# A change to a kernel

A Trainium2 kernel in raw Bass. Each change is traced through the code before it is run; then its result is given, and at the end why.

## The inputs

From the reference program:

~~~python
kernel_name = 'mk_conv_seq_d1_conv_nhwc64_3f3014'
_drawn_inputs = setup_inputs
def setup_inputs(seed: int = 0):
    np.random.seed(seed)
    _w = jnp.asarray
    def _rec_inputs():
        import jax
        import jax.numpy as jnp
        _gk = jax.random.key(seed)
        x = -8.161e-05 + 0.9999 * jax.random.normal(jax.random.fold_in(_gk, 1), (8, 512, 207, 64), jnp.float32)
        return x
    x = _rec_inputs()
    def _L0_conv_setup():
        import jax, jax.numpy as jnp
        import numpy as np
        from jax import lax
        _DEC_LO = np.array([-0.010597401784997278, 0.032883011666982945, 0.030841381835986965, -0.18703481171888114, -0.02798376941698385, 0.6308807679295904, 0.7148465705525415, 0.23037781330885523], dtype=np.float32)
        _DEC_HI = np.array([-0.23037781330885523, 0.7148465705525415, -0.6308807679295904, -0.02798376941698385, 0.18703481171888114, 0.030841381835986965, -0.032883011666982945, -0.010597401784997278], dtype=np.float32)
        _L = 8
        _LEVEL = 3
        _ANA_K = jnp.asarray(np.stack([_DEC_LO[::-1].copy(), _DEC_HI[::-1].copy()]))[:, None, :]
        _SYN_K = jnp.asarray(np.stack([_DEC_LO, _DEC_HI]))[None, :, :]
        def _dwt(sig):
            out = lax.conv_general_dilated(sig[:, None, :], _ANA_K, (2,), [(_L - 2, _L - 1)], dimension_numbers=('NCH', 'OIH', 'NCH'))
            return (out[:, 0], out[:, 1])
        def _idwt(ca, cd):
            lhs = jnp.stack([ca, cd], axis=1)
            out = lax.conv_general_dilated(lhs, _SYN_K, (1,), [(1, 1)], lhs_dilation=(2,), dimension_numbers=('NCH', 'OIH', 'NCH'))
            return out[:, 0]
        key = jax.random.key(seed)
        ks = jax.random.split(key, 4)
        B, T, N, D = (8, 512, 207, 64)
        x = jax.random.normal(ks[0], (B, T, N, D), dtype=jnp.float32)
        component_weights = jax.random.normal(ks[1], (_LEVEL + 1, 1, 1, D, 1), dtype=jnp.float32) * 0.2
        proj_w = jax.random.normal(ks[2], (D, D), dtype=jnp.float32) * (1.0 / np.sqrt(D).astype(np.float32))
        proj_b = jax.random.normal(ks[3], (D,), dtype=jnp.float32) * 0.01
        return {'x': x, 'component_weights': component_weights, 'proj_w': proj_w, 'proj_b': proj_b}
    _L0_conv_all = _L0_conv_setup()
    _L0_conv_in = {k: v for k, v in _L0_conv_all.items() if k in ('component_weights', 'proj_w', 'proj_b', )}
    del _L0_conv_all
    return {
        "x": x,
        "L0_conv_component_weights": _L0_conv_in["component_weights"],
        "L0_conv_proj_w": _L0_conv_in["proj_w"],
        "L0_conv_proj_b": _L0_conv_in["proj_b"],
    }
def setup_inputs(seed=0):
    import zlib
    import numpy as np
    out = dict(_drawn_inputs(seed))
    spreads = {}
    factors = {'L0_conv_proj_b': 4.73}
    for name, (base, spread) in spreads.items():
        noise = np.random.default_rng([zlib.crc32(name.encode()), seed]).standard_normal(out[name].shape)
        drawn = base * np.exp(spread * noise) if base else spread * noise
        out[name] = jnp.asarray(drawn.astype(out[name].dtype))
    for name, factor in factors.items():
        out[name] = (out[name] * factor).astype(out[name].dtype)
    return out
~~~

## The kernel

This version passes the check below.

~~~python
import concourse.bass as bass
from concourse import mybir
from contextlib import ExitStack
import numpy as np
BATCH, TIME, NODES, CHANNELS = 8, 512, 207, 64
LEVELS = 3
COMPONENTS = LEVELS + 1
PERIOD = 2 ** LEVELS
WINDOW = 128
WINDOWS = TIME // WINDOW
STEP = WINDOW // PERIOD
CORE = [STEP, STEP, 2 * STEP, 4 * STEP]
HALO = [6, 6, 5, 3]
HALO_COLS = sum(HALO)
COLS = WINDOW + HALO_COLS
QUAD = 32
PART_WINDOWS = 2
PARTS = WINDOWS // PART_WINDOWS
PART_COLS = PART_WINDOWS * WINDOW + HALO_COLS
SEAM = PART_WINDOWS * WINDOW
PAIR = 2 * CHANNELS
PAIRS = 4
GROUP = PAIRS * PAIR
TILES = WINDOWS + 1
EDGE = WINDOWS
SLOTS = 4
SLOT_NODES = 18
SLOT_PAIRS = SLOT_NODES // 2
SLOT = SLOT_NODES * CHANNELS
SLOTS_ALL = BATCH * NODES // SLOT_NODES
TURNS = SLOTS_ALL // SLOTS
GROUPS = SLOTS * SLOT_PAIRS // PAIRS
COEF_SETS = 3
DEC_LO = np.array([-0.010597401784997278, 0.032883011666982945, 0.030841381835986965, -0.18703481171888114,
                   -0.02798376941698385, 0.6308807679295904, 0.7148465705525415, 0.23037781330885523], np.float32)
DEC_HI = np.array([-0.23037781330885523, 0.7148465705525415, -0.6308807679295904, -0.02798376941698385,
                   0.18703481171888114, 0.030841381835986965, -0.032883011666982945, -0.010597401784997278],
                  np.float32)
def level_matrices(n):
    taps = len(DEC_LO)
    m = (n + 2 * taps - 3 - taps) // 2 + 1
    ana = np.zeros((2, m, n))
    syn = np.zeros((2, n, m))
    for f, h in enumerate((DEC_LO, DEC_HI)):
        for k in range(m):
            for j in range(taps):
                t = 2 * k + j - (taps - 2)
                if 0 <= t < n:
                    ana[f, k, t] = h[taps - 1 - j]
        for t in range(n):
            for j in range(taps):
                q = t + j - 1
                if q >= 0 and q % 2 == 0 and q // 2 < m:
                    syn[f, t, q // 2] = h[j]
    return ana, syn
def column_layout():
    cols = []
    for lo, hi in (([0] * 4, HALO), (HALO, CORE), (CORE, [c + h for c, h in zip(CORE, HALO)])):
        for i in range(COMPONENTS):
            cols += [(i, k) for k in range(lo[i], hi[i])]
    return cols
def window_matrices():
    n, to_parent, from_parent = TIME, np.eye(TIME), np.eye(TIME)
    analysis, synthesis = [], []
    for _ in range(LEVELS):
        ana, syn = level_matrices(n)
        analysis.insert(0, ana[1] @ to_parent)
        synthesis.insert(0, from_parent @ syn[1])
        to_parent, from_parent = ana[0] @ to_parent, from_parent @ syn[0]
        n = ana.shape[1]
    analysis.insert(0, to_parent)
    synthesis.insert(0, from_parent)
    t0 = WINDOW
    a = np.zeros((WINDOW, COLS), np.float32)
    s = np.zeros((COLS, WINDOW), np.float32)
    for c, (i, k) in enumerate(column_layout()):
        a[:, c] = analysis[i][CORE[i] + k, t0:t0 + WINDOW]
        s[c, :] = synthesis[i][t0:t0 + WINDOW, CORE[i] + k]
    edge = np.zeros((WINDOWS, QUAD, WINDOW), np.float32)
    edge[:, 0:HALO_COLS, :] = s[WINDOW:COLS, :]
    return a, np.ascontiguousarray(s[0:WINDOW]), edge.reshape(WINDOWS * QUAD, WINDOW)
BANK = [[(g + w) % 2 for w in range(TILES)] for g in range(GROUPS)]
BANK[GROUPS - 1] = [0, 1, 1, 0, 1]
def tile_before(g, w):
    order = [b for banks in BANK for b in banks]
    n = g * TILES + w
    back = 1
    while order[(n - back) % len(order)] != order[n]:
        back += 1
    return back
def wavelet_mix(nc, x, comp_w, w_t, bias, analysis_m, synthesis_m, edge_m, out):
    fp32 = mybir.dt.float32
    fp32r = mybir.dt.float32r
    ALU = mybir.AluOpType
    ACT = mybir.ActivationFunctionType
    ENG = mybir.EngineType
    def by_window(ap):
        return ap.rearrange("b (w p) n d -> b p w (n d)", p=WINDOW)
    x_view, out_view = by_window(x), by_window(out)
    with ExitStack() as ctx:
        def sb(name, shape, dtype=fp32):
            return ctx.enter_context(nc.sbuf_tensor(name, shape, dtype))
        def pb(name, shape):
            return ctx.enter_context(nc.psum_tensor(name, shape, fp32))
        def sem(name):
            return ctx.enter_context(nc.semaphore(name))
        x_sb = sb("x_sb", [WINDOW, WINDOWS, SLOTS * SLOT])
        analysis_sb = sb("analysis_sb", [WINDOW, COLS])
        synthesis_sb = sb("synthesis_sb", [WINDOW, WINDOW])
        synthesis_hi = sb("synthesis_hi", [WINDOW, WINDOW], fp32r)
        synthesis_lo = sb("synthesis_lo", [WINDOW, WINDOW], fp32r)
        edge_sb = sb("edge_sb", [WINDOWS * QUAD, WINDOW])
        edge_hi = sb("edge_hi", [WINDOWS * QUAD, WINDOW], fp32r)
        edge_lo = sb("edge_lo", [WINDOWS * QUAD, WINDOW], fp32r)
        w_sb = sb("w_sb", [PAIR, PAIR])
        comp_sb = sb("comp_sb", [PAIR, COMPONENTS])
        scale_sb = sb("scale_sb", [PAIR, PARTS, PART_COLS])
        bias_sb = sb("bias_sb", [WINDOW, GROUP])
        coefs_sb = sb("coefs_sb", [PAIR, COEF_SETS * PAIRS, PARTS * PART_COLS])
        edge_cols = sb("edge_cols", [PAIR, COEF_SETS * PAIRS, WINDOWS, QUAD])
        proj_hi = [sb(f"proj_hi{w}", [128, GROUP], fp32r) for w in range(TILES)]
        proj_lo = [sb(f"proj_lo{w}", [128, GROUP], fp32r) for w in range(TILES)]
        coefs_ps = pb("coefs_ps", [PAIR, PARTS, 512])
        proj_ps = [pb(f"proj_ps{i}", [128, GROUP]) for i in range(2)]
        synth_ps = pb("synth_ps", [WINDOW, WINDOWS, GROUP])
        cleared = sem("cleared")
        padded = sem("padded")
        analysis_loaded = sem("analysis_loaded")
        comp_loaded = sem("comp_loaded")
        w_loaded = sem("w_loaded")
        bias_loaded = sem("bias_loaded")
        consts_loaded = sem("consts_loaded")
        scale_built = sem("scale_built")
        hi_built = sem("hi_built")
        lo_built = sem("lo_built")
        first_loaded = [sem(f"first_loaded{i}") for i in range(3)]
        loaded = [sem(f"loaded{s}") for s in range(SLOTS)]
        stored = [sem(f"stored{s}") for s in range(SLOTS)]
        analysed = sem("analysed")
        scaled = sem("scaled")
        seamed = sem("seamed")
        projected = sem("projected")
        hi_copied = sem("hi_copied")
        lo_copied = sem("lo_copied")
        synthesised = sem("synthesised")
        completed = sem("completed")
        biased = sem("biased")
        summed = sem("summed")
        SLOT_DMAS = 2
        FIRST_NODES = [0, 4, 10, SLOT_NODES]
        def coefs_of(g, p):
            return coefs_sb[:, (g % COEF_SETS) * PAIRS + p, :]
        def edges_of(g, p):
            return edge_cols[:, (g % COEF_SETS) * PAIRS + p, :, :]
        def window_cols(w):
            at = (w // PART_WINDOWS) * PART_COLS + (w % PART_WINDOWS) * WINDOW
            return slice(at, at + WINDOW)
        block = ctx.enter_context(nc.Block())
        @block.sync
        def _(sp):
            def slot_views(k, view, first=0, last=SLOT_NODES):
                s = k % SLOTS
                node = k * SLOT_NODES + first
                end = k * SLOT_NODES + last
                parts = []
                while node < end:
                    b, n = node // NODES, node % NODES
                    count = min(end - node, NODES - n)
                    at = s * SLOT + (node - k * SLOT_NODES) * CHANNELS
                    parts.append((view[b, :, :, n * CHANNELS:(n + count) * CHANNELS],
                                  x_sb[:, :, at:at + count * CHANNELS]))
                    node += count
                return parts
            def halves(parts):
                if len(parts) == SLOT_DMAS:
                    return parts
                (dram, slot), = parts
                return [(dram[:, 0:2, :], slot[:, 0:2, :]), (dram[:, 2:4, :], slot[:, 2:4, :])]
            def load_slot(k):
                for dram, slot in halves(slot_views(k, x_view)):
                    sp.dma_start(slot, dram).then_inc(loaded[k % SLOTS], 16)
            def store_slot(k):
                for dram, slot in halves(slot_views(k, out_view)):
                    sp.dma_start(dram, slot).then_inc(stored[k % SLOTS], 16)
            for i in range(3):
                (dram, slot), = slot_views(0, x_view, FIRST_NODES[i], FIRST_NODES[i + 1])
                sp.dma_start(slot, dram).then_inc(first_loaded[i], 16)
            sp.wait_ge(consts_loaded, 16 * 2)
            for k in range(1, SLOTS - 1):
                load_slot(k)
            for k in range(SLOTS_ALL):
                turn, s = k // SLOTS, k % SLOTS
                groups = turn * GROUPS + -(-(s + 1) * SLOT_PAIRS // PAIRS)
                sp.wait_ge(summed, groups * WINDOWS)
                store_slot(k)
                ahead = k + SLOTS - 1
                if ahead < SLOTS_ALL:
                    if k > 0:
                        before = k - 1
                        sp.wait_ge(stored[before % SLOTS], (before // SLOTS + 1) * 16 * SLOT_DMAS)
                    load_slot(ahead)
            for s in range(SLOTS):
                sp.wait_ge(stored[s], TURNS * 16 * SLOT_DMAS)
        @block.gpsimd
        def _(pool):
            nc.gpsimd.memset(edge_cols[:, :, :, HALO_COLS:QUAD], 0.0).then_inc(padded, 1)
            pool.wait_ge(comp_loaded, 2 * 16)
            for part in range(PARTS):
                at = 0
                for lo, hi, reps in (([0] * COMPONENTS, HALO, PART_WINDOWS + 1), (HALO, CORE, PART_WINDOWS)):
                    for i in range(COMPONENTS):
                        n = hi[i] - lo[i]
                        for r in range(reps):
                            c = r * WINDOW + at
                            last = nc.gpsimd.tensor_copy(scale_sb[:, part, c:c + n],
                                                         comp_sb[:, i:i + 1].to_broadcast([PAIR, n]))
                        at += n
            last.then_inc(scale_built, 1)
            pool.wait_ge(bias_loaded, 16)
            def add_seam(turn, g, p):
                done = (turn * GROUPS + g) * PAIRS + p
                coefs = coefs_of(g, p)
                halo, own = coefs[:, SEAM:SEAM + HALO_COLS], coefs[:, PART_COLS:PART_COLS + HALO_COLS]
                pool.wait_ge(scaled, done + 1)
                nc.gpsimd.tensor_tensor(edges_of(g, p)[:, 1, 0:HALO_COLS], halo, own, ALU.add)
                nc.gpsimd.tensor_copy(edges_of(g, p)[:, 0, 0:HALO_COLS], coefs[:, WINDOW:WINDOW + HALO_COLS])
                nc.gpsimd.tensor_copy(edges_of(g, p)[:, 2:4, 0:HALO_COLS],
                                      bass.AP(coefs.tensor, coefs.offset + PART_COLS + WINDOW,
                                              [coefs.ap[0], (WINDOW, 2), (1, HALO_COLS)]))
                nc.gpsimd.tensor_tensor(own, halo, own, ALU.add).then_inc(seamed, 1)
            def add_bias(turn, g, w):
                pool.wait_ge(analysed, (turn * GROUPS + g + 1) * PAIRS)
                cols = x_sb[:, w, g * GROUP:(g + 1) * GROUP]
                nc.gpsimd.tensor_tensor(cols, cols, bias_sb[:, :], ALU.add).then_inc(biased, 1)
            def turn_of(turn, last=False):
                for g in range(GROUPS):
                    def seam_ahead(p):
                        if g + 1 < GROUPS:
                            add_seam(turn, g + 1, p)
                        elif not last:
                            add_seam(turn + 1, 0, p)
                    for w in range(WINDOWS):
                        add_bias(turn, g, w)
                        seam_ahead(w)
            for p in range(PAIRS):
                add_seam(0, 0, p)
            turn_of(0)
            with nc.Fori(1, TURNS - 1, engines=(ENG.Pool,), hint_back_edge=True) as turn:
                turn_of(turn)
            turn_of(TURNS - 1, last=True)
        @block.tensor
        def _(pe):
            pe.wait_ge(analysis_loaded, 16)
            def analyse(turn, g, p, first):
                done = (turn * GROUPS + g) * PAIRS + p
                local = g * PAIRS + p
                slot = local // SLOT_PAIRS
                if first and slot == 0:
                    for i in range(3):
                        if 2 * local == FIRST_NODES[i]:
                            pe.wait_ge(first_loaded[i], 16)
                elif local % SLOT_PAIRS == 0:
                    before = 0 if slot == 0 else 16 * SLOT_DMAS
                    pe.wait_ge(loaded[slot], turn * (16 * SLOT_DMAS) + before)
                if not (first and local == 0):
                    pe.wait_ge(scaled, done)
                for w in range(WINDOWS):
                    at = (w % PART_WINDOWS) * WINDOW
                    mm = nc.tensor.matmul(coefs_ps[:, w // PART_WINDOWS, at:at + COLS],
                                          x_sb[:, w, local * PAIR:(local + 1) * PAIR], analysis_sb[:, :],
                                          start=w % PART_WINDOWS == 0, stop=w % PART_WINDOWS == PART_WINDOWS - 1,
                                          skip_group_check=True)
                mm.then_inc(analysed, 1)
            def project(turn, g, w, first):
                group = turn * GROUPS + g
                back = tile_before(g, w)
                if not (first and g * TILES + w - back < 0):
                    pe.wait_ge(lo_copied, group * TILES + (w + 1 - back))
                ps = proj_ps[BANK[g][w]]
                for p in range(PAIRS):
                    if w == 0:
                        pe.wait_ge(scaled, group * PAIRS + (p + 1))
                    elif w == PART_WINDOWS:
                        pe.wait_ge(seamed, group * PAIRS + (p + 1))
                    if w == EDGE:
                        coefs = edges_of(g, p).rearrange("c v k -> c (v k)")
                    else:
                        coefs = coefs_of(g, p)[:, window_cols(w)]
                    mm = nc.tensor.matmul(ps[:, p * PAIR:(p + 1) * PAIR], coefs, w_sb[:, :], start=True, stop=True)
                mm.then_inc(projected, 1)
            def synthesise(turn, g, w, first):
                group = turn * GROUPS + g
                pe.wait_ge(lo_copied, group * TILES + (w + 1))
                if not (first and g == 0):
                    pe.wait_ge(summed, group * WINDOWS + (w + 1 - WINDOWS))
                rec = synth_ps[:, w, :]
                nc.tensor.matmul(rec, synthesis_lo[:, :], proj_hi[w][:, :], start=True, stop=False)
                nc.tensor.matmul(rec, synthesis_hi[:, :], proj_lo[w][:, :], start=False, stop=False)
                nc.tensor.matmul(rec, synthesis_hi[:, :], proj_hi[w][:, :], start=False,
                                 stop=False).then_inc(synthesised, 1)
            def synthesise_edges(turn, g):
                group = turn * GROUPS + g
                pe.wait_ge(lo_copied, group * TILES + TILES)
                for step, (weight, moving) in enumerate(((edge_lo, proj_hi), (edge_hi, proj_lo), (edge_hi, proj_hi))):
                    for w in range(WINDOWS):
                        quad = slice(w * QUAD, (w + 1) * QUAD)
                        mm = nc.tensor.matmul(synth_ps[:, w, :], weight[quad, :], moving[EDGE][quad, :],
                                              start=False, stop=step == 2)
                        if step == 2:
                            mm.then_inc(completed, 1)
            def turn_of(turn, first=False, last=False):
                for g in range(GROUPS):
                    def analyse_ahead(p):
                        if g + 1 < GROUPS:
                            analyse(turn, g + 1, p, first)
                        elif not last:
                            analyse(turn + 1, 0, p, False)
                    def synthesise_behind(w):
                        if g > 0:
                            synthesise(turn, g - 1, w, first)
                        elif not first:
                            synthesise(turn - 1, GROUPS - 1, w, False)
                    def edges_behind():
                        if g > 0:
                            synthesise_edges(turn, g - 1)
                        elif not first:
                            synthesise_edges(turn - 1, GROUPS - 1)
                    project(turn, g, 0, first)
                    synthesise_behind(2)
                    analyse_ahead(0)
                    project(turn, g, 1, first)
                    synthesise_behind(3)
                    analyse_ahead(1)
                    edges_behind()
                    project(turn, g, 2, first)
                    analyse_ahead(2)
                    synthesise(turn, g, 0, first)
                    project(turn, g, 3, first)
                    analyse_ahead(3)
                    synthesise(turn, g, 1, first)
                    project(turn, g, EDGE, first)
            for p in range(PAIRS):
                analyse(0, 0, p, True)
            pe.wait_ge(w_loaded, 2 * 16)
            pe.wait_ge(padded, 1)
            pe.wait_ge(lo_built, 2)
            turn_of(0, first=True)
            with nc.Fori(1, TURNS - 1, engines=(ENG.PE,), hint_back_edge=True) as turn:
                turn_of(turn)
            turn_of(TURNS - 1, last=True)
            for w in (2, 3):
                synthesise(TURNS - 1, GROUPS - 1, w, False)
            synthesise_edges(TURNS - 1, GROUPS - 1)
        @block.scalar
        def _(act):
            halves = [slice(side * CHANNELS, (side + 1) * CHANNELS) for side in range(2)]
            for half in halves:
                act.dma_start(comp_sb[half, :], comp_w).then_inc(comp_loaded, 16)
            act.dma_start(analysis_sb[:, :], analysis_m).then_inc(analysis_loaded, 16)
            act.wait_ge(cleared, 1)
            for half in halves:
                act.dma_start(w_sb[half, half], w_t).then_inc(w_loaded, 16)
            act.dma_start(synthesis_sb[:, :], synthesis_m).then_inc(consts_loaded, 16)
            act.dma_start(edge_sb[:, :], edge_m).then_inc(consts_loaded, 16)
            act.dma_start(bias_sb[:, :], bias).then_inc(bias_loaded, 16)
            act.wait_ge(consts_loaded, 16 * 2)
            nc.scalar.activation(synthesis_hi[:, :], synthesis_sb[:, :], ACT.Copy).then_inc(hi_built, 1)
            nc.scalar.activation(edge_hi[:, :], edge_sb[:, :], ACT.Copy).then_inc(hi_built, 1)
            def turn_of(turn, first=False):
                for g in range(GROUPS):
                    for w in range(TILES):
                        group = turn * GROUPS + g
                        act.wait_ge(projected, group * TILES + (w + 1))
                        if not (first and g == 0):
                            if w == EDGE:
                                act.wait_ge(completed, group * WINDOWS)
                            else:
                                act.wait_ge(synthesised, group * WINDOWS + (w + 1 - WINDOWS))
                        nc.scalar.activation(proj_hi[w][:, :], proj_ps[BANK[g][w]][:, :],
                                             ACT.Copy).then_inc(hi_copied, 1)
            turn_of(0, first=True)
            with nc.Fori(1, TURNS, engines=(ENG.Activation,), hint_back_edge=True) as turn:
                turn_of(turn)
        @block.vector
        def _(dve):
            nc.vector.memset(w_sb[:, :], 0.0).then_inc(cleared, 1)
            dve.wait_ge(scale_built, 1)
            def scale_pair(turn, g, p, first):
                group = turn * GROUPS + g
                dve.wait_ge(analysed, group * PAIRS + (p + 1))
                if p == 0 and not (first and g < COEF_SETS):
                    dve.wait_ge(projected, (group - COEF_SETS + 1) * TILES)
                nc.vector.tensor_tensor(coefs_of(g, p).rearrange("c (two k) -> c two k", two=PARTS)[:, :, 0:PART_COLS],
                                        coefs_ps[:, :, 0:PART_COLS], scale_sb[:, :, :],
                                        ALU.mult).then_inc(scaled, 1)
            def split_low(turn, g, w):
                dve.wait_ge(hi_copied, (turn * GROUPS + g) * TILES + (w + 1))
                nc.vector.tensor_tensor(proj_lo[w][:, :], proj_ps[BANK[g][w]][:, :],
                                        proj_hi[w][:, :].bitcast(fp32), ALU.subtract).then_inc(lo_copied, 1)
            def add_window(turn, g, w):
                group = turn * GROUPS + g
                dve.wait_ge(completed, group * WINDOWS + (w + 1))
                dve.wait_ge(biased, group * WINDOWS + (w + 1))
                cols = x_sb[:, w, g * GROUP:(g + 1) * GROUP]
                nc.vector.tensor_tensor(cols, synth_ps[:, w, :], cols, ALU.add).then_inc(summed, 1)
            def turn_of(turn, first=False, last=False):
                for g in range(GROUPS):
                    def scale_ahead(p):
                        if g + 1 < GROUPS:
                            scale_pair(turn, g + 1, p, first)
                        elif not last:
                            scale_pair(turn + 1, 0, p, False)
                    def add_behind(w):
                        if g > 0:
                            add_window(turn, g - 1, w)
                        elif not first:
                            add_window(turn - 1, GROUPS - 1, w)
                    def edge_behind():
                        if g > 0:
                            split_low(turn, g - 1, EDGE)
                        elif not first:
                            split_low(turn - 1, GROUPS - 1, EDGE)
                    edge_behind()
                    split_low(turn, g, 0)
                    scale_ahead(0)
                    split_low(turn, g, 1)
                    scale_ahead(1)
                    add_behind(0)
                    add_behind(1)
                    split_low(turn, g, 2)
                    scale_ahead(2)
                    add_behind(2)
                    split_low(turn, g, 3)
                    scale_ahead(3)
                    add_behind(3)
            for p in range(PAIRS):
                scale_pair(0, 0, p, True)
            dve.wait_ge(hi_built, 2)
            nc.vector.tensor_tensor(synthesis_lo[:, :], synthesis_sb[:, :], synthesis_hi[:, :].bitcast(fp32),
                                    ALU.subtract).then_inc(lo_built, 1)
            nc.vector.tensor_tensor(edge_lo[:, :], edge_sb[:, :], edge_hi[:, :].bitcast(fp32),
                                    ALU.subtract).then_inc(lo_built, 1)
            turn_of(0, first=True)
            with nc.Fori(1, TURNS - 1, engines=(ENG.DVE,), hint_back_edge=True) as turn:
                turn_of(turn)
            turn_of(TURNS - 1, last=True)
            split_low(TURNS - 1, GROUPS - 1, EDGE)
            for w in range(WINDOWS):
                add_window(TURNS - 1, GROUPS - 1, w)
def kernel(x, L0_conv_component_weights, L0_conv_proj_w, L0_conv_proj_b):
    import concourse.bacc as bacc
    from concourse.bass_utils import run_bass_kernel_spmd
    analysis_m, synthesis_m, edge_m = window_matrices()
    arrays = {
        "x": np.ascontiguousarray(x),
        "comp_w": np.ascontiguousarray(np.asarray(L0_conv_component_weights).reshape(COMPONENTS, CHANNELS).T),
        "w_t": np.ascontiguousarray(np.asarray(L0_conv_proj_w).T),
        "bias": np.tile(np.asarray(L0_conv_proj_b).reshape(1, CHANNELS), (WINDOW, 2 * PAIRS)),
        "analysis_m": analysis_m,
        "synthesis_m": synthesis_m,
        "edge_m": edge_m,
    }
    nc = bacc.Bacc("TRN2", target_bir_lowering=False, num_devices=1)
    args = [nc.dram_tensor(name, a.shape, mybir.dt.from_np(a.dtype), kind="ExternalInput").ap()
            for name, a in arrays.items()]
    out = nc.dram_tensor("out", (BATCH, TIME, NODES, CHANNELS), mybir.dt.float32, kind="ExternalOutput").ap()
    wavelet_mix(nc, *args, out)
    result = run_bass_kernel_spmd(nc, [arrays], core_ids=[0])
    return result.results[0]["out"]
~~~

## The check

Each version is built for the chip and then run in the instruction-level simulator with its race detector on. The run must end, and the outputs must be finite and agree with the reference within bounds. A version can fail by a data race, a semaphore race, a deadlock, NaN or inf, wrong values, a read of memory that it has not written, or a refusal by the build. The simulator fills memory that was never written with NaN and refuses most reads of bytes that still belong to an earlier tile.

## Change 1, to the kernel above

~~~diff
--- before.py
+++ after.py
@@ -1,6 +1,7 @@
 import concourse.bass as bass
 from concourse import mybir
 from contextlib import ExitStack
+import itertools
 import numpy as np
 BATCH, TIME, NODES, CHANNELS = 8, 512, 207, 64
 LEVELS = 3
@@ -21,8 +22,10 @@
 PAIR = 2 * CHANNELS
 PAIRS = 4
 GROUP = PAIRS * PAIR
-TILES = WINDOWS + 1
-EDGE = WINDOWS
+TAIL = WINDOWS
+TILE_ORDER = [0, 1, 2, TAIL, 3]
+TILES = len(TILE_ORDER)
+TAIL_QUAD = 2
 SLOTS = 4
 SLOT_NODES = 18
 SLOT_PAIRS = SLOT_NODES // 2
@@ -36,6 +39,15 @@
 DEC_HI = np.array([-0.23037781330885523, 0.7148465705525415, -0.6308807679295904, -0.02798376941698385,
                    0.18703481171888114, 0.030841381835986965, -0.032883011666982945, -0.010597401784997278],
                   np.float32)
+FIRST, REST = list(range(HALO_COLS)), list(range(HALO_COLS, WINDOW))
+OWN = [FIRST + REST, REST[0:QUAD] + FIRST + REST[QUAD:], REST + FIRST]
+ORDERS = len(OWN)
+ORDER_OF = [0, 0, 1, 2]
+AT = [0, WINDOW, WINDOW, 0]
+OWN_AT = [0, WINDOW, WINDOW + HALO_COLS, HALO_COLS]
+EDGE_QUAD = [0, 1, 3, TAIL_QUAD]
+EDGE_ROW = [0, 0, QUAD - HALO_COLS, 0]
+SEAM_OWN = PART_COLS + OWN_AT[2] + QUAD
 def level_matrices(n):
     taps = len(DEC_LO)
     m = (n + 2 * taps - 3 - taps) // 2 + 1
@@ -76,18 +88,32 @@
     for c, (i, k) in enumerate(column_layout()):
         a[:, c] = analysis[i][CORE[i] + k, t0:t0 + WINDOW]
         s[c, :] = synthesis[i][t0:t0 + WINDOW, CORE[i] + k]
+    halo = a[:, WINDOW:COLS]
+    a = [np.concatenate([a[:, 0:WINDOW], halo], 1)] + [np.concatenate([halo, a[:, OWN[v]]], 1) for v in (1, 2)]
     edge = np.zeros((WINDOWS, QUAD, WINDOW), np.float32)
-    edge[:, 0:HALO_COLS, :] = s[WINDOW:COLS, :]
-    return a, np.ascontiguousarray(s[0:WINDOW]), edge.reshape(WINDOWS * QUAD, WINDOW)
-BANK = [[(g + w) % 2 for w in range(TILES)] for g in range(GROUPS)]
-BANK[GROUPS - 1] = [0, 1, 1, 0, 1]
-def tile_before(g, w):
+    for w in range(WINDOWS):
+        edge[EDGE_QUAD[w], EDGE_ROW[w]:EDGE_ROW[w] + HALO_COLS, :] = s[WINDOW:COLS, :]
+    return (np.concatenate(a, 1), np.concatenate([s[OWN[v]] for v in range(ORDERS)], 1),
+            edge.reshape(WINDOWS * QUAD, WINDOW))
+BANK = [[(g + i) % 2 for i in range(TILES)] for g in range(GROUPS)]
+def tile_before(g, i):
     order = [b for banks in BANK for b in banks]
-    n = g * TILES + w
+    n = g * TILES + i
     back = 1
-    while order[(n - back) % len(order)] != order[n]:
+    while order[n - back] != order[n]:
         back += 1
-    return back
+    return (n - back) // TILES, TILE_ORDER[(n - back) % TILES]
+def component_runs(part):
+    of = [i for i, _ in column_layout()]
+    if part == 0:
+        cols = of[0:WINDOW] + of
+    else:
+        cols = of[WINDOW:COLS] + [of[c] for c in OWN[ORDER_OF[3]]] + [of[c] for c in OWN[ORDER_OF[2]]]
+    first = 0
+    for i, run in itertools.groupby(cols):
+        n = len(list(run))
+        yield first, n, i
+        first += n
 def wavelet_mix(nc, x, comp_w, w_t, bias, analysis_m, synthesis_m, edge_m, out):
     fp32 = mybir.dt.float32
     fp32r = mybir.dt.float32r
@@ -105,10 +131,10 @@
         def sem(name):
             return ctx.enter_context(nc.semaphore(name))
         x_sb = sb("x_sb", [WINDOW, WINDOWS, SLOTS * SLOT])
-        analysis_sb = sb("analysis_sb", [WINDOW, COLS])
-        synthesis_sb = sb("synthesis_sb", [WINDOW, WINDOW])
-        synthesis_hi = sb("synthesis_hi", [WINDOW, WINDOW], fp32r)
-        synthesis_lo = sb("synthesis_lo", [WINDOW, WINDOW], fp32r)
+        analysis_sb = sb("analysis_sb", [WINDOW, ORDERS, COLS])
+        synthesis_sb = sb("synthesis_sb", [WINDOW, ORDERS, WINDOW])
+        synthesis_hi = sb("synthesis_hi", [WINDOW, ORDERS, WINDOW], fp32r)
+        synthesis_lo = sb("synthesis_lo", [WINDOW, ORDERS, WINDOW], fp32r)
         edge_sb = sb("edge_sb", [WINDOWS * QUAD, WINDOW])
         edge_hi = sb("edge_hi", [WINDOWS * QUAD, WINDOW], fp32r)
         edge_lo = sb("edge_lo", [WINDOWS * QUAD, WINDOW], fp32r)
@@ -117,14 +143,15 @@
         scale_sb = sb("scale_sb", [PAIR, PARTS, PART_COLS])
         bias_sb = sb("bias_sb", [WINDOW, GROUP])
         coefs_sb = sb("coefs_sb", [PAIR, COEF_SETS * PAIRS, PARTS * PART_COLS])
-        edge_cols = sb("edge_cols", [PAIR, COEF_SETS * PAIRS, WINDOWS, QUAD])
-        proj_hi = [sb(f"proj_hi{w}", [128, GROUP], fp32r) for w in range(TILES)]
-        proj_lo = [sb(f"proj_lo{w}", [128, GROUP], fp32r) for w in range(TILES)]
+        proj_hi = [sb(f"proj_hi{w}", [128, GROUP], fp32r) for w in range(WINDOWS)]
+        proj_lo = [sb(f"proj_lo{w}", [128, GROUP], fp32r) for w in range(WINDOWS)]
+        tail_sb = sb("tail_sb", [128, GROUP])
+        tail_hi = sb("tail_hi", [128, GROUP], fp32r)
+        tail_lo = sb("tail_lo", [128, GROUP], fp32r)
         coefs_ps = pb("coefs_ps", [PAIR, PARTS, 512])
         proj_ps = [pb(f"proj_ps{i}", [128, GROUP]) for i in range(2)]
         synth_ps = pb("synth_ps", [WINDOW, WINDOWS, GROUP])
         cleared = sem("cleared")
-        padded = sem("padded")
         analysis_loaded = sem("analysis_loaded")
         comp_loaded = sem("comp_loaded")
         w_loaded = sem("w_loaded")
@@ -142,6 +169,9 @@
         projected = sem("projected")
         hi_copied = sem("hi_copied")
         lo_copied = sem("lo_copied")
+        turned = sem("turned")
+        tail_hi_copied = sem("tail_hi_copied")
+        tail_lo_copied = sem("tail_lo_copied")
         synthesised = sem("synthesised")
         completed = sem("completed")
         biased = sem("biased")
@@ -150,11 +180,12 @@
         FIRST_NODES = [0, 4, 10, SLOT_NODES]
         def coefs_of(g, p):
             return coefs_sb[:, (g % COEF_SETS) * PAIRS + p, :]
-        def edges_of(g, p):
-            return edge_cols[:, (g % COEF_SETS) * PAIRS + p, :, :]
-        def window_cols(w):
-            at = (w // PART_WINDOWS) * PART_COLS + (w % PART_WINDOWS) * WINDOW
+        def own_cols(w):
+            at = (w // PART_WINDOWS) * PART_COLS + OWN_AT[w]
             return slice(at, at + WINDOW)
+        def quad(q):
+            return slice(q * QUAD, (q + 1) * QUAD)
+        tail_rows = quad(TAIL_QUAD)
         block = ctx.enter_context(nc.Block())
         @block.sync
         def _(sp):
@@ -203,31 +234,25 @@
                 sp.wait_ge(stored[s], TURNS * 16 * SLOT_DMAS)
         @block.gpsimd
         def _(pool):
-            nc.gpsimd.memset(edge_cols[:, :, :, HALO_COLS:QUAD], 0.0).then_inc(padded, 1)
             pool.wait_ge(comp_loaded, 2 * 16)
             for part in range(PARTS):
-                at = 0
-                for lo, hi, reps in (([0] * COMPONENTS, HALO, PART_WINDOWS + 1), (HALO, CORE, PART_WINDOWS)):
-                    for i in range(COMPONENTS):
-                        n = hi[i] - lo[i]
-                        for r in range(reps):
-                            c = r * WINDOW + at
-                            last = nc.gpsimd.tensor_copy(scale_sb[:, part, c:c + n],
-                                                         comp_sb[:, i:i + 1].to_broadcast([PAIR, n]))
-                        at += n
+                for c, n, i in component_runs(part):
+                    last = nc.gpsimd.tensor_copy(scale_sb[:, part, c:c + n],
+                                                 comp_sb[:, i:i + 1].to_broadcast([PAIR, n]))
             last.then_inc(scale_built, 1)
             pool.wait_ge(bias_loaded, 16)
             def add_seam(turn, g, p):
                 done = (turn * GROUPS + g) * PAIRS + p
                 coefs = coefs_of(g, p)
-                halo, own = coefs[:, SEAM:SEAM + HALO_COLS], coefs[:, PART_COLS:PART_COLS + HALO_COLS]
+                halo, own = coefs[:, SEAM:SEAM + HALO_COLS], coefs[:, SEAM_OWN:SEAM_OWN + HALO_COLS]
                 pool.wait_ge(scaled, done + 1)
-                nc.gpsimd.tensor_tensor(edges_of(g, p)[:, 1, 0:HALO_COLS], halo, own, ALU.add)
-                nc.gpsimd.tensor_copy(edges_of(g, p)[:, 0, 0:HALO_COLS], coefs[:, WINDOW:WINDOW + HALO_COLS])
-                nc.gpsimd.tensor_copy(edges_of(g, p)[:, 2:4, 0:HALO_COLS],
-                                      bass.AP(coefs.tensor, coefs.offset + PART_COLS + WINDOW,
-                                              [coefs.ap[0], (WINDOW, 2), (1, HALO_COLS)]))
                 nc.gpsimd.tensor_tensor(own, halo, own, ALU.add).then_inc(seamed, 1)
+            def split_tail(turn, g):
+                pool.wait_ge(biased, (turn * GROUPS + g + 1) * WINDOWS)
+                pool.wait_ge(tail_hi_copied, turn * GROUPS + g + 1)
+                nc.gpsimd.tensor_tensor(tail_lo[tail_rows, :], tail_sb[tail_rows, :],
+                                        tail_hi[tail_rows, :].bitcast(fp32), ALU.subtract).then_inc(tail_lo_copied, 1)
+                pool.wait_ge(tail_lo_copied, turn * GROUPS + g + 1)
             def add_bias(turn, g, w):
                 pool.wait_ge(analysed, (turn * GROUPS + g + 1) * PAIRS)
                 cols = x_sb[:, w, g * GROUP:(g + 1) * GROUP]
@@ -241,6 +266,8 @@
                             add_seam(turn + 1, 0, p)
                     for w in range(WINDOWS):
                         add_bias(turn, g, w)
+                        if w == WINDOWS - 1:
+                            split_tail(turn, g)
                         seam_ahead(w)
             for p in range(PAIRS):
                 add_seam(0, 0, p)
@@ -265,46 +292,56 @@
                 if not (first and local == 0):
                     pe.wait_ge(scaled, done)
                 for w in range(WINDOWS):
-                    at = (w % PART_WINDOWS) * WINDOW
-                    mm = nc.tensor.matmul(coefs_ps[:, w // PART_WINDOWS, at:at + COLS],
-                                          x_sb[:, w, local * PAIR:(local + 1) * PAIR], analysis_sb[:, :],
+                    mm = nc.tensor.matmul(coefs_ps[:, w // PART_WINDOWS, AT[w]:AT[w] + COLS],
+                                          x_sb[:, w, local * PAIR:(local + 1) * PAIR],
+                                          analysis_sb[:, ORDER_OF[w], :],
                                           start=w % PART_WINDOWS == 0, stop=w % PART_WINDOWS == PART_WINDOWS - 1,
                                           skip_group_check=True)
                 mm.then_inc(analysed, 1)
+            def wait_for_bank(turn, g, i, first):
+                before, tile = tile_before(g, i)
+                if not (first and before < 0):
+                    group = turn * GROUPS + before
+                    if tile == TAIL:
+                        pe.wait_ge(turned, group + 1)
+                    else:
+                        pe.wait_ge(lo_copied, group * WINDOWS + (tile + 1))
+                return proj_ps[BANK[g][i]]
             def project(turn, g, w, first):
                 group = turn * GROUPS + g
-                back = tile_before(g, w)
-                if not (first and g * TILES + w - back < 0):
-                    pe.wait_ge(lo_copied, group * TILES + (w + 1 - back))
-                ps = proj_ps[BANK[g][w]]
+                ps = wait_for_bank(turn, g, TILE_ORDER.index(w), first)
                 for p in range(PAIRS):
                     if w == 0:
                         pe.wait_ge(scaled, group * PAIRS + (p + 1))
-                    elif w == PART_WINDOWS:
+                    elif w == 2:
                         pe.wait_ge(seamed, group * PAIRS + (p + 1))
-                    if w == EDGE:
-                        coefs = edges_of(g, p).rearrange("c v k -> c (v k)")
-                    else:
-                        coefs = coefs_of(g, p)[:, window_cols(w)]
-                    mm = nc.tensor.matmul(ps[:, p * PAIR:(p + 1) * PAIR], coefs, w_sb[:, :], start=True, stop=True)
+                    mm = nc.tensor.matmul(ps[:, p * PAIR:(p + 1) * PAIR], coefs_of(g, p)[:, own_cols(w)], w_sb[:, :],
+                                          start=True, stop=True)
                 mm.then_inc(projected, 1)
+            def project_tail(turn, g, first):
+                ps = wait_for_bank(turn, g, TILE_ORDER.index(TAIL), first)
+                at = (g % COEF_SETS) * PAIRS
+                nc.tensor.matmul(ps[:, 0:PAIRS * QUAD], w_sb[:, :],
+                                 coefs_sb[:, at:at + PAIRS, PART_COLS:PART_COLS + QUAD],
+                                 start=True, stop=True).then_inc(projected, 1)
             def synthesise(turn, g, w, first):
                 group = turn * GROUPS + g
-                pe.wait_ge(lo_copied, group * TILES + (w + 1))
+                pe.wait_ge(lo_copied, group * WINDOWS + (w + 1))
                 if not (first and g == 0):
                     pe.wait_ge(summed, group * WINDOWS + (w + 1 - WINDOWS))
                 rec = synth_ps[:, w, :]
-                nc.tensor.matmul(rec, synthesis_lo[:, :], proj_hi[w][:, :], start=True, stop=False)
-                nc.tensor.matmul(rec, synthesis_hi[:, :], proj_lo[w][:, :], start=False, stop=False)
-                nc.tensor.matmul(rec, synthesis_hi[:, :], proj_hi[w][:, :], start=False,
-                                 stop=False).then_inc(synthesised, 1)
+                hi, lo = synthesis_hi[:, ORDER_OF[w], :], synthesis_lo[:, ORDER_OF[w], :]
+                nc.tensor.matmul(rec, lo, proj_hi[w][:, :], start=True, stop=False)
+                nc.tensor.matmul(rec, hi, proj_lo[w][:, :], start=False, stop=False)
+                nc.tensor.matmul(rec, hi, proj_hi[w][:, :], start=False, stop=False).then_inc(synthesised, 1)
             def synthesise_edges(turn, g):
-                group = turn * GROUPS + g
-                pe.wait_ge(lo_copied, group * TILES + TILES)
-                for step, (weight, moving) in enumerate(((edge_lo, proj_hi), (edge_hi, proj_lo), (edge_hi, proj_hi))):
+                pe.wait_ge(tail_lo_copied, turn * GROUPS + g + 1)
+                source_hi, source_lo = proj_hi[1:] + [tail_hi], proj_lo[1:] + [tail_lo]
+                for step, (weight, moving) in enumerate(((edge_lo, source_hi), (edge_hi, source_lo),
+                                                         (edge_hi, source_hi))):
                     for w in range(WINDOWS):
-                        quad = slice(w * QUAD, (w + 1) * QUAD)
-                        mm = nc.tensor.matmul(synth_ps[:, w, :], weight[quad, :], moving[EDGE][quad, :],
+                        rows = quad(EDGE_QUAD[w])
+                        mm = nc.tensor.matmul(synth_ps[:, w, :], weight[rows, :], moving[w][rows, :],
                                               start=False, stop=step == 2)
                         if step == 2:
                             mm.then_inc(completed, 1)
@@ -326,58 +363,62 @@
                         elif not first:
                             synthesise_edges(turn - 1, GROUPS - 1)
                     project(turn, g, 0, first)
-                    synthesise_behind(2)
+                    synthesise_behind(3)
                     analyse_ahead(0)
+                    edges_behind()
                     project(turn, g, 1, first)
-                    synthesise_behind(3)
                     analyse_ahead(1)
-                    edges_behind()
+                    synthesise(turn, g, 0, first)
                     project(turn, g, 2, first)
                     analyse_ahead(2)
-                    synthesise(turn, g, 0, first)
+                    synthesise(turn, g, 1, first)
+                    project_tail(turn, g, first)
                     project(turn, g, 3, first)
                     analyse_ahead(3)
-                    synthesise(turn, g, 1, first)
-                    project(turn, g, EDGE, first)
+                    synthesise(turn, g, 2, first)
             for p in range(PAIRS):
                 analyse(0, 0, p, True)
             pe.wait_ge(w_loaded, 2 * 16)
-            pe.wait_ge(padded, 1)
             pe.wait_ge(lo_built, 2)
             turn_of(0, first=True)
             with nc.Fori(1, TURNS - 1, engines=(ENG.PE,), hint_back_edge=True) as turn:
                 turn_of(turn)
             turn_of(TURNS - 1, last=True)
-            for w in (2, 3):
-                synthesise(TURNS - 1, GROUPS - 1, w, False)
+            synthesise(TURNS - 1, GROUPS - 1, 3, False)
             synthesise_edges(TURNS - 1, GROUPS - 1)
         @block.scalar
         def _(act):
             halves = [slice(side * CHANNELS, (side + 1) * CHANNELS) for side in range(2)]
             for half in halves:
                 act.dma_start(comp_sb[half, :], comp_w).then_inc(comp_loaded, 16)
-            act.dma_start(analysis_sb[:, :], analysis_m).then_inc(analysis_loaded, 16)
+            act.dma_start(analysis_sb[:, :, :].rearrange("t v c -> t (v c)"), analysis_m).then_inc(analysis_loaded, 16)
             act.wait_ge(cleared, 1)
             for half in halves:
                 act.dma_start(w_sb[half, half], w_t).then_inc(w_loaded, 16)
-            act.dma_start(synthesis_sb[:, :], synthesis_m).then_inc(consts_loaded, 16)
+            act.dma_start(synthesis_sb[:, :, :].rearrange("k v t -> k (v t)"), synthesis_m).then_inc(consts_loaded, 16)
             act.dma_start(edge_sb[:, :], edge_m).then_inc(consts_loaded, 16)
             act.dma_start(bias_sb[:, :], bias).then_inc(bias_loaded, 16)
             act.wait_ge(consts_loaded, 16 * 2)
-            nc.scalar.activation(synthesis_hi[:, :], synthesis_sb[:, :], ACT.Copy).then_inc(hi_built, 1)
+            nc.scalar.activation(synthesis_hi[:, :, :], synthesis_sb[:, :, :], ACT.Copy).then_inc(hi_built, 1)
             nc.scalar.activation(edge_hi[:, :], edge_sb[:, :], ACT.Copy).then_inc(hi_built, 1)
+            def copy_high(turn, g, w, first):
+                group = turn * GROUPS + g
+                act.wait_ge(projected, group * TILES + (TILE_ORDER.index(w) + 1))
+                if not (first and g == 0):
+                    if w == 0:
+                        act.wait_ge(synthesised, group * WINDOWS + (1 - WINDOWS))
+                    else:
+                        act.wait_ge(completed, group * WINDOWS)
+                nc.scalar.activation(proj_hi[w][:, :], proj_ps[BANK[g][TILE_ORDER.index(w)]][:, :],
+                                     ACT.Copy).then_inc(hi_copied, 1)
+            def copy_tail_high(turn, g):
+                act.wait_ge(turned, turn * GROUPS + g + 1)
+                nc.scalar.activation(tail_hi[tail_rows, :], tail_sb[tail_rows, :], ACT.Copy).then_inc(tail_hi_copied, 1)
             def turn_of(turn, first=False):
                 for g in range(GROUPS):
-                    for w in range(TILES):
-                        group = turn * GROUPS + g
-                        act.wait_ge(projected, group * TILES + (w + 1))
-                        if not (first and g == 0):
-                            if w == EDGE:
-                                act.wait_ge(completed, group * WINDOWS)
-                            else:
-                                act.wait_ge(synthesised, group * WINDOWS + (w + 1 - WINDOWS))
-                        nc.scalar.activation(proj_hi[w][:, :], proj_ps[BANK[g][w]][:, :],
-                                             ACT.Copy).then_inc(hi_copied, 1)
+                    for w in range(WINDOWS):
+                        copy_high(turn, g, w, first)
+                    copy_tail_high(turn, g)
             turn_of(0, first=True)
             with nc.Fori(1, TURNS, engines=(ENG.Activation,), hint_back_edge=True) as turn:
                 turn_of(turn)
@@ -394,9 +435,20 @@
                                         coefs_ps[:, :, 0:PART_COLS], scale_sb[:, :, :],
                                         ALU.mult).then_inc(scaled, 1)
             def split_low(turn, g, w):
-                dve.wait_ge(hi_copied, (turn * GROUPS + g) * TILES + (w + 1))
-                nc.vector.tensor_tensor(proj_lo[w][:, :], proj_ps[BANK[g][w]][:, :],
+                dve.wait_ge(hi_copied, (turn * GROUPS + g) * WINDOWS + (w + 1))
+                nc.vector.tensor_tensor(proj_lo[w][:, :], proj_ps[BANK[g][TILE_ORDER.index(w)]][:, :],
                                         proj_hi[w][:, :].bitcast(fp32), ALU.subtract).then_inc(lo_copied, 1)
+            def turn_tail(turn, g, first):
+                group = turn * GROUPS + g
+                ps = proj_ps[BANK[g][TILE_ORDER.index(TAIL)]]
+                dve.wait_ge(projected, group * TILES + (TILE_ORDER.index(TAIL) + 1))
+                if not (first and g == 0):
+                    dve.wait_ge(tail_lo_copied, group)
+                for q in range(PAIR // QUAD):
+                    last = nc.vector.transpose(
+                        tail_sb[tail_rows, :].rearrange("k (p e) -> k p e", e=PAIR)[:, :, quad(q)],
+                        ps[quad(q), 0:PAIRS * QUAD].rearrange("e (p k) -> e p k", k=QUAD))
+                last.then_inc(turned, 1)
             def add_window(turn, g, w):
                 group = turn * GROUPS + g
                 dve.wait_ge(completed, group * WINDOWS + (w + 1))
@@ -415,28 +467,23 @@
                             add_window(turn, g - 1, w)
                         elif not first:
                             add_window(turn - 1, GROUPS - 1, w)
-                    def edge_behind():
-                        if g > 0:
-                            split_low(turn, g - 1, EDGE)
-                        elif not first:
-                            split_low(turn - 1, GROUPS - 1, EDGE)
-                    edge_behind()
                     split_low(turn, g, 0)
                     scale_ahead(0)
+                    add_behind(0)
+                    add_behind(1)
                     split_low(turn, g, 1)
                     scale_ahead(1)
-                    add_behind(0)
-                    add_behind(1)
+                    add_behind(2)
+                    add_behind(3)
                     split_low(turn, g, 2)
                     scale_ahead(2)
-                    add_behind(2)
+                    turn_tail(turn, g, first)
                     split_low(turn, g, 3)
                     scale_ahead(3)
-                    add_behind(3)
             for p in range(PAIRS):
                 scale_pair(0, 0, p, True)
             dve.wait_ge(hi_built, 2)
-            nc.vector.tensor_tensor(synthesis_lo[:, :], synthesis_sb[:, :], synthesis_hi[:, :].bitcast(fp32),
+            nc.vector.tensor_tensor(synthesis_lo[:, :, :], synthesis_sb[:, :, :], synthesis_hi[:, :, :].bitcast(fp32),
                                     ALU.subtract).then_inc(lo_built, 1)
             nc.vector.tensor_tensor(edge_lo[:, :], edge_sb[:, :], edge_hi[:, :].bitcast(fp32),
                                     ALU.subtract).then_inc(lo_built, 1)
@@ -444,7 +491,6 @@
             with nc.Fori(1, TURNS - 1, engines=(ENG.DVE,), hint_back_edge=True) as turn:
                 turn_of(turn)
             turn_of(TURNS - 1, last=True)
-            split_low(TURNS - 1, GROUPS - 1, EDGE)
             for w in range(WINDOWS):
                 add_window(TURNS - 1, GROUPS - 1, w)
 def kernel(x, L0_conv_component_weights, L0_conv_proj_w, L0_conv_proj_b):
~~~

### Trace

1. Hunks in order.
- Constants: `TILE_ORDER = [0, 1, 2, TAIL, 3]`, three row orders `OWN`, placements `AT`/`OWN_AT`, edge placement `EDGE_QUAD`/`EDGE_ROW`, and `SEAM_OWN`.
- `window_matrices` returns three analysis and three synthesis orders. `tile_before` returns (group, tile). `component_runs` lays out `scale_sb`.
- Buffers: `edge_cols` and `padded` go, as does the fifth `proj_hi`/`proj_lo`; `tail_sb`, `tail_hi`, `tail_lo` and the semaphores `turned`, `tail_hi_copied`, `tail_lo_copied` come.
- Pool: the seam shrinks to one add, and `split_tail` is new. PE: new analysis columns, `project_tail`, edges taken from neighbouring tiles, new order. ACT: `copy_high`, `copy_tail_high`. DVE: `turn_tail`, new order.

2. Column layout, with HALO_COLS = 20, COLS = 148, PART_COLS = 276. In part 0, window 0 writes 0..147 (own, halo) and window 1 writes 128..275. Window 0's halo at 128..147 falls on window 1's FIRST columns. In part 1, window 2 writes 128..275 as halo 128..147, own 148..275; window 3 writes 0..147 as halo 0..19, REST 20..127, FIRST 128..147. Window 2's halo falls on window 3's FIRST.

3. Does window 3, with `start` False, accumulate onto stale columns 0..127? Window 2's matmul has `start` True. As the Trainium skill's PSUM page states, that clears the written bits of the whole 2 KiB bank on the quadrants written, so columns 0..127 are overwritten and 128..147 added. Correct values result.

4. `own_cols`: w = 0 at 0, w = 1 at 128, w = 2 at 276+148 = 424, w = 3 at 276+20 = 296. Window 2's order has FIRST after 32 REST columns, so it starts at 456; `SEAM_OWN` = 276+148+32 = 456. The Pool add writes 456..475 and window 3's own is 296..423, disjoint. `project` of w = 2 waits `seamed`.

5. `component_runs`: part 0 gives 128+148 = 276 columns, part 1 gives 20+128+128 = 276. The order (halo, OWN[2], OWN[1]) matches window 3 then window 2. Every `scale_sb` column read is written.

6. Edges. Window 0 takes quad 0 of tile 1, where FIRST is at rows 0..19. Window 1 takes quad 1 of tile 2: FIRST at 32..51, row offset 0. Window 2 takes quad 3 of tile 3: FIRST at 108..127, offset 12 = QUAD - HALO_COLS. Window 3 takes the tail in quad 2, offset 0. Other edge rows are zero, and the synthesis rows `s[OWN[v]]` follow each tile's order. The comprehension that builds `a` still sees the array, as the name is rebound afterwards.

7. Tail arithmetic. `project_tail` gives out[e, (p,k)] = sum over c of w_sb[c,e]·coefs[c,p,k], N = 128 in one bank. Each 32×32 transpose of quad q yields tail_sb[64+k, p·128+32q+e], matching the column order of `proj_hi`. Columns 20..31 of the read are scaled REST data and meet zero edge rows.

8. Operand legality. The moving operand is `[128, 4, 32]` against a flat 128-column output, equal counts. The transpose reads PSUM partitions q·32 and writes SBUF partitions 64..95; the skill gives DVE transpose as 32×32 blocks, and does not say how its fp32 multi-block form is checked. The Pool op touches only SBUF. No printed line is in conflict.

9. Banks: `BANK[g][i] = (g+i)%2` alternates through 45 tiles. At the turn boundary, (8, 4) and (0, 0) share bank 0. `tile_before(0,0)` steps back 1 to (-1, tile 3), so PE waits `lo_copied` ≥ (9·turn-1)·4+4. `tile_before(0,1)`: index 0 and -1 are bank 0, index -2 is bank 1, so (-1, TAIL), waiting `turned`. Elsewhere back is 2: tile 0 waits the preceding group's tail, tile 1 its tile 3, tile 2 waits tile 0, TAIL waits tile 1, tile 3 waits tile 2. In turn 0 negative groups skip.

10. Does `lo_copied` cover ACT's read of the bank? `split_low` waits `hi_copied` first, so yes. The tail bank is read only by DVE, and `turned` is on the last of four transposes. VectorE is strict FIFO in the skill, with each start held for the pipe to empty, so the earlier three are complete.

11. Reuse of tiles. `proj_hi[0]` is overwritten after `synthesised` ≥ 4·group-3, its only readers being the prior `synthesise(…, 0)`. Tiles 1..3 are also edge sources, and `copy_high` waits `completed` ≥ 4·group, covering all edge matmuls. `proj_lo` follows through `hi_copied`.

12. Tail buffers. `tail_sb` rewrite waits `tail_lo_copied` ≥ group; Pool got there after `tail_hi_copied`, so both readers ended. `tail_hi` rewrite follows `turned`, hence Pool's read, and ACT's earlier wait on `completed`, hence PE's read. `tail_lo` rewrite follows `tail_hi_copied` and therefore that same `completed`. PE reads both after `tail_lo_copied`, rows 64..95 only, all written.

13. `coefs_sb` reuse: `projected` ≥ (group-2)·5 still counts all five tiles including the tail. Removed `edge_cols` leaves no reader, so dropping `padded` strands nothing.

14. Deadlock, group g. PE: project 0, synthesise(g-1,3), analyse(g+1,0), edges(g-1), project 1. The edges wait Pool's `split_tail(g-1)`, which needs ACT and DVE's tail of g-1, with DVE needing only tail g-1 projected. Before it Pool does `add_seam(g,2)`, scaled ahead of `turn_tail(g-1)`. No need of PE's group g.

15. DVE's add(g-1,0) needs `completed`, issued before project 1. PE's project_tail needs split 1, behind adds 0 and 1, both satisfied. project 3 needs split 2, behind scale 1 and adds 2, 3; analyse 1 and the edges precede it. scale 2 needs analyse 2, issued before the tail. synthesise(g,0) needs add(g-1,0), available. At the turn boundary, project 0 needs split 3, which needs only project 3 and the tail.

16. First and last trips: g = 0 of turn 0 skips old waits. In the last turn PE ends with synthesise 3 and edges, DVE with four adds; Pool's last `split_tail` feeds those edges. `biased` and `summed` counts stay 4 per group.

17. Space: `edge_cols` frees 6144 B, tails and matrices add about 2048+4256 B net; x_sb is 73728 B, so there is ample room.

18. Weighing: no fault found. The riskiest new access is the tail triple, closed by `dve.wait_ge(tail_lo_copied, group)` and `act.wait_ge(completed, group * WINDOWS)`. The remaining doubt is a builder refusal of the transpose or the 3-D moving operand. The forecast is a pass.

Verdict before the run: it passes the check (chance of passing: 80 in 100).

### Result

The version passed the check. It also gave the right result on a Trainium2 chip.

## Why change 1 passed

A near version failed with a data race:

~~~text
RaceCondition: Serialization hazard (Pool instruction with Q7 core 4 reading SBUF partitions 64-79 then Pool instruction with Q7 core 0 reading SBUF partitions 64-79): the earlier instruction is Pool instruction #57 and engine Pool is only synchronized with Pool instructions through #50 when the current instruction issues; two Q7 cores both reading, or both writing, the same 16 SBUF partitions at the same time can corrupt data and hang the Pool engine (seen on trn2 hardware). Make the Pool engine wait for the earlier instruction's completion before it issues the current one.
Earlier instruction:
[cut]
~~~

From that version to this one:

~~~diff
--- before.py
+++ after.py
@@ -249,7 +249,9 @@
                 nc.gpsimd.tensor_tensor(own, halo, own, ALU.add).then_inc(seamed, 1)
             def split_tail(turn, g):
+                pool.wait_ge(biased, (turn * GROUPS + g + 1) * WINDOWS)
                 pool.wait_ge(tail_hi_copied, turn * GROUPS + g + 1)
                 nc.gpsimd.tensor_tensor(tail_lo[tail_rows, :], tail_sb[tail_rows, :],
                                         tail_hi[tail_rows, :].bitcast(fp32), ALU.subtract).then_inc(tail_lo_copied, 1)
+                pool.wait_ge(tail_lo_copied, turn * GROUPS + g + 1)
             def add_bias(turn, g, w):
                 pool.wait_ge(analysed, (turn * GROUPS + g + 1) * PAIRS)
~~~

The easiest break is the new Pool subtraction in `split_tail`. Its operands are `tail_rows`, partitions 64 to 95. By the settled rule Q7 cores are counted from the operand's start, so core 0 works on 64-79 there, while in `add_bias`, which spans 128 partitions from 0, core 4 owns 64-79. The GPSIMD page says consecutive Pool instructions are no barrier between cores; the message adds that two cores both reading, or both writing, the same 16 partitions can corrupt data and hang the engine.

The version holds because `pool.wait_ge(biased, (turn * GROUPS + g + 1) * WINDOWS)` stops the subtraction until the group's fourth `add_bias` is complete on all cores; earlier seam work then is too.

The near version lacked that wait. Its message, core 4 then core 0 on 64-79, is the full-height-then-tail order, so the later one is `split_tail`, the only Pool instruction that starts at partition 64; the earlier is a full-height one, `add_bias` or `add_seam`, and its name is cut. `pool.wait_ge(tail_hi_copied, ...)` did not help: it orders ACT, not the group's `add_bias` reads. The closing `pool.wait_ge(tail_lo_copied, ...)` guards the reverse order, subtraction before the next `add_seam`; its removal alone was not run.

The trace in hindsight. The pass was reached without the deciding risk. Step 8 closed the Pool operand with "touches only SBUF" and never asked which cores serve partitions 64-95; neither added Pool wait was weighed, and step 18 ranked the tail buffers riskiest.

Step 10, "each start held for the pipe to empty": the VectorE page holds a start only on conditions; the last three of these transposes qualify because their PSUM inputs start in quadrants 1, 2, 3, each another quadrant than the transpose before.

Step 11, "its only readers being the prior `synthesise(…, 0)`": `split_low` on DVE also reads `proj_hi[0]`; it is covered, because that `synthesise` waits `lo_copied` first.

Step 14, "needing only tail g-1 projected": `turn_tail` also waits `tail_lo_copied`. Step 15, "needs only project 3 and the tail": `copy_high` also waits `completed`. Neither adds a cycle.

The result settles step 8's doubts on the transpose and the 3-D moving operand; the chip run was also right.

To carry over. When a Pool instruction starting at a nonzero partition is added among full-height ones, check for a completion wait on Pool's own work both before and after it, since core numbering follows the operand's start partition.
